# A change to a kernel

A Trainium2 kernel in raw Bass. Each change is traced through the code before it is run; then its result is given, and at the end why.

## The inputs

From the reference program:

~~~python
kernel_name = 'mk_sandwich_d1_jaxref_r4_72d827'
_drawn_inputs = setup_inputs
def setup_inputs(seed: int=0):
    np.random.seed(seed)
    _w = jnp.asarray
    def _L0_attn_setup():
        import jax, jax.numpy as jnp
        import numpy as np
        D_MODEL = 256
        NUM_HEADS = 16
        D_H = D_MODEL // NUM_HEADS
        BATCH, SEQ = (4, 512)
        key = jax.random.key(seed)
        kx, kq, kk, kv, ko = jax.random.split(key, 5)
        sigma = (2.0 / (D_MODEL + D_MODEL)) ** 0.5
        def trunc(k):
            return jax.random.truncated_normal(k, -3.0, 3.0, (D_MODEL, D_MODEL), dtype=jnp.float32) * sigma
        return {'x': jax.random.normal(kx, (BATCH, SEQ, D_MODEL), dtype=jnp.float32), 'Wq': trunc(kq), 'Wk': trunc(kk), 'Wv': trunc(kv), 'Wo': trunc(ko)}
    _L0_attn_in = _L0_attn_setup()
    def _L0_ffn_setup():
        import jax, jax.numpy as jnp
        import numpy as np
        ALPHA = 1.702
        LIMIT = 7.0
        TOP_K = 2
        key = jax.random.key(seed)
        ks = jax.random.split(key, 4)
        B, S, H, E, I = (2, 256, 256, 8, 512)
        return {'hidden_states': jax.random.normal(ks[0], (B, S, H), jnp.float32), 'router_weight': jax.random.normal(ks[1], (E, H), jnp.float32), 'router_bias': jnp.zeros((E,), jnp.float32), 'gate_up_proj': jax.random.normal(ks[2], (E, H, 2 * I), jnp.float32) * 0.02, 'gate_up_bias': jnp.zeros((E, 2 * I), jnp.float32), 'down_proj': jax.random.normal(ks[3], (E, I, H), jnp.float32) * 0.02, 'down_bias': jnp.zeros((E, H), jnp.float32)}
    _L0_ffn_in = _L0_ffn_setup()
    _d = {'L0_attn_x': _L0_attn_in['x'], 'L0_attn_Wq': _L0_attn_in['Wq'], 'L0_attn_Wk': _L0_attn_in['Wk'], 'L0_attn_Wv': _L0_attn_in['Wv'], 'L0_attn_Wo': _L0_attn_in['Wo'], 'L0_ffn_router_weight': _L0_ffn_in['router_weight'], 'L0_ffn_router_bias': _L0_ffn_in['router_bias'], 'L0_ffn_gate_up_proj': _L0_ffn_in['gate_up_proj'], 'L0_ffn_gate_up_bias': _L0_ffn_in['gate_up_bias'], 'L0_ffn_down_proj': _L0_ffn_in['down_proj'], 'L0_ffn_down_bias': _L0_ffn_in['down_bias']}
    _x0 = _d['L0_attn_x']
    _d['L0_attn_x'] = jax.random.normal(jax.random.fold_in(jax.random.key(seed), 1), (8, 1024, 256), dtype=_x0.dtype)
    del _x0
    return _d
def setup_inputs(seed=0):
    import zlib
    import numpy as np
    out = dict(_drawn_inputs(seed))
    spreads = {'L0_ffn_router_bias': (0.0, 0.486),
     'L0_ffn_gate_up_bias': (0.0, 0.1),
     'L0_ffn_down_bias': (0.0, 0.1)}
    factors = {}
    for name, (base, spread) in spreads.items():
        noise = np.random.default_rng([zlib.crc32(name.encode()), seed]).standard_normal(out[name].shape)
        drawn = base * np.exp(spread * noise) if base else spread * noise
        out[name] = jnp.asarray(drawn.astype(out[name].dtype))
    for name, factor in factors.items():
        out[name] = (out[name] * factor).astype(out[name].dtype)
    return out
~~~

## The kernel

This version passes the check below. Parts that the changes do not touch are left out, as marked.

~~~python
from contextlib import ExitStack
import concourse.bass as bass
from concourse import mybir
ALU = mybir.AluOpType
ACT = mybir.ActivationFunctionType
AX = mybir.AxisListType
F32 = mybir.dt.float32
BF16 = mybir.dt.bfloat16
I32 = mybir.dt.int32
U32 = mybir.dt.uint32
P = 128
QUAD = 32
B, S, D = 8, 1024, 256
T = B * S
H, DH = 16, 16
KT = D // P
HALF = 512
# ... lines 18 to 20 left out
E, I = 8, 512
# ... lines 22 to 31 left out
TILES = T * TOPK // P + E
# ... lines 33 to 56 left out
def due(starts, offset, slot):
    return [n for n, start in enumerate(starts) if start + offset == slot]
def attention_layer(nc, x, wq_t, wk_t, wv_t, wo_t, router_t, router_bias, qk_parts, v_aug, o_t, rden, x1, xs, acc, consts, ident_b, after,
                    kept, expert_weights, w_dn_in, biases_in):
    HEADS, QUADS = B * H, B * H // 4
    SETS, AHEAD = 3, 6
    MAXC = [(i, k0, min(HALF, (i + 1) * P - k0)) for i in range(SB) for k0 in range(0, (i + 1) * P, HALF)]
    EXPC = [(j, q0 := max(j * P, bank * HALF), (bank + 1) * HALF - q0)
            for bank in range(2) for j in range(SB) if j * P < (bank + 1) * HALF]
    NM, NE = len(MAXC), len(EXPC)
    FIRST = sum(q0 < HALF for j, q0, w in EXPC)
    RS, RE, RP, RJ = 3, 3, 16, 4
    ROWS_AT, HIGH_AT = 7, 3
    LOWEST = -3.0e38
    DIAGONAL = [c for c, (j, q0, w) in enumerate(EXPC) if q0 == j * P]
    ND = len(DIAGONAL)
    PAIRS, PER = T // 256, 4
    WIDE = 2 * P
# ... lines 75 to 89 stand in the diff
    iota_e = consts["iota_e"]
    with ExitStack() as ctx:
        def sb(name, shape, dt=F32):
            return ctx.enter_context(nc.sbuf_tensor(name, shape, dt))
        def sem(name):
            return ctx.enter_context(nc.semaphore(name))
        space, w_dn, b_dn, b_gu, gate_up_bias, down, down_bias = expert_weights
        w_qk = space[:, 0:1024].rearrange("p (k n) -> p k n", k=KT)
        w_v = space[:, 1024:1536].rearrange("p (k n) -> p k n", k=KT)
        ax = space[:, 1536:2560].rearrange("p (u c d) -> p u c d", u=2, c=2)
        xn = space[:, 2560:3072].rearrange("p (c d) -> p c d", c=2)
        xn_t = space[:, 3072:4096].rearrange("p (u k t) -> p u k t", u=2, k=KT)
# ... lines 102 to 116 left out
        a_stats = sb("a_stats", [P, 2, 6])
# ... lines 118 to 122 left out
        w_o = sb("w_o", [P, KT, D])
        w_r = sb("w_r", [P, KT, E])
        bias_r = sb("bias_r", [P, E])
        o_in = sb("o_in", [P, 2, KT, WIDE])
        den = sb("den", [P, 2, H * WIDE // P])
        rd_in = sb("rd_in", [P, 2, KT, WIDE])
        cx = sb("c_x", [P, 2, 2, D])
        y = sb("c_y", [P, 2, 2, D])
        x1_sb = sb("x1_sb", [P, 2, 2, D])
        h = sb("c_h", [P, 2, 2 * PER, ROW])
        h_t = sb("h_t", [P, KT, WIDE])
        c_stats = sb("c_stats", [P, 2, 2, 6])
# ... lines 135 to 139 left out
        logits = sb("logits", [P, 2, 2 * PER, E])
        top = sb("top", [P, 2, 2 * PER, E])
        top_at = sb("top_at", [P, 2, 2 * PER, E], U32)
# ... lines 143 to 159 left out
        step = sb("step", [P, E])
# ... lines 161 to 163 left out
        ps_s = ctx.enter_context(nc.psum_tensor("ps_s", [P, RS, HALF], F32))
        ps_e = ctx.enter_context(nc.psum_tensor("ps_e", [P, RE, HALF], F32))
        ps_o = ctx.enter_context(nc.psum_tensor("ps_o", [P, HALF], F32))
        ps_w = ctx.enter_context(nc.psum_tensor("ps_w", [P, HALF], F32))
# ... lines 168 to 175 left out
        qkv_w_in, v_ones = sem("qkv_w_in"), sem("v_ones")
        ax_in = [sem(f"ax_in{u}") for u in range(2)]
        a_st, a_agg, a_varred, a_negated, a_rooted, a_shifted = (sem("a_" + n) for n in ("st", "agg", "var", "neg", "root", "shift"))
        a_xn, a_tps, a_xt, a_qk, a_p1, a_r1, a_p2, a_p3, a_v, a_vout = (sem("a_" + n) for n in (
# ... lines 180 to 184 left out
        den_in, rd_out, rd_loads, cx_in = ([sem(f"{n}{u}") for u in range(2)] for n in ("den_in", "rd_out", "rd_loads", "cx_in"))
        c_den, c_on, c_w, c_raw, c_st, c_agg, c_varred, c_negated, c_rooted, c_shifted = (sem("c_" + n) for n in (
            "den", "on", "w", "raw", "st", "agg", "var", "neg", "root", "shift"))
        c_yn, c_x1, c_hn, c_tps, c_ht, c_r, c_lg, c_top, c_ix = (sem("c_" + n) for n in (
# ... lines 189 to 195 left out
        x_v = x.rearrange("b (j c p) d -> (b j) p c d", c=2, p=P)
# ... lines 197 to 209 left out
        def _(sp):
# ... lines 211 to 224 left out
            for j, w in enumerate((wq_t, wk_t)):
                sp.dma_start(w_qk[:, :, j * D:(j + 1) * D], w.rearrange("(k p) n -> p k n", p=P)).then_inc(qkv_w_in, 16)
            sp.dma_start(w_v, wv_t.rearrange("(k p) n -> p k n", p=P)).then_inc(qkv_w_in, 16)
            sp.dma_start(w_o[:], wo_t.rearrange("(k p) n -> p k n", p=P)).then_inc(c_weights_in, 16)
            sp.dma_start(w_r[:], router_t.rearrange("(k p) n -> p k n", p=P)).then_inc(c_weights_in, 16)
            sp.dma_start(bias_r[:], router_bias.rearrange("(a e) -> a e", a=1).broadcast_to([P, E])).then_inc(c_weights_in, 16)
            sp.wait_ge(blank_set, 1)
            sp.dma_start(acc[0:P], blank[:, 0:D]).then_inc(acc_zero, 16)
            sp.dma_start(xs[DUMMY:DUMMY + SPARE * P].rearrange("(c p) d -> p c d", p=P),
# ... lines 234 to 244 stand in the diff
                        sp.dma_start(qk_parts[b, m // 2, m % 2, :, :, j * WIDE:(j + 1) * WIDE].rearrange("z p t -> p z t"),
                                     parts[:, u, :, m]).then_inc(qk_out[u], 16)
                    sp.wait_ge(a_vout, a + 1)
                    sp.dma_start(v_aug[b, :, :, 2 * j:2 * j + 2].rearrange("s p c h d -> p s (c h d)"),
                                 vout[:, u].rearrange("p s c h d -> p s (c h d)")).then_inc(v_out[u], 16)
                if g == BEGIN:
                    for u in range(2):
                        sp.wait_ge(qk_out[u], EARLY // 2 * Q_STORES * 16)
                        sp.wait_ge(v_out[u], EARLY // 2 * 16)
                    for early in range(SETS):
                        load_heads(early)
                    for early in range(SETS):
                        load_values(early)
                for r in due(C_AT, -6, g):
# ... lines 259 to 264 stand in the diff
                    sp.wait_ge(e_done, quad * NE * 4)
                    load_heads(quad + 2)
                if 0 <= quad < QUADS and c == 6:
                    sp.wait_ge(o_copied, 2 * quad + 1)
                    sp.dma_start(o_t[quad, :, 0:HALF], ot[:, 0]).then_inc(o_out[0], 16)
                if 0 < quad <= QUADS and c == 2:
                    sp.wait_ge(o_copied, 2 * quad)
                    sp.dma_start(o_t[quad - 1, :, HALF:S], ot[:, 1]).then_inc(o_out[1], 16)
                    if quad + 2 < QUADS:
                        for u in range(2):
                            sp.wait_ge(v_out[u], ((quad + 2) // 4 + 1) * PER // 2 * 16)
                        load_values(quad + 2)
# ... lines 277 to 283 stand in the diff
                        sp.wait_ge(rd_out[u], r // 2 * 16)
                    sp.dma_start(den[:, u], den_v[b, j]).then_inc(den_in[u], 16)
                    if r >= 2:
# ... lines 287 to 303 stand in the diff
                    for u in range(2):
                        sp.wait_ge(qk_out[u], PAIRS // 2 * Q_STORES * 16)
                        sp.wait_ge(v_out[u], PAIRS // 2 * 16)
                    sp.wait_ge(a_v, PAIRS)
# ... lines 308 to 324 left out
        def _(pool):
# ... lines 326 to 330 left out
            def third(a, m):
                u, n = a % 2, 2 * a + m
                pool.wait_ge(a_p2, n + 1)
                pool.tensor_tensor(parts[:, u, 2, 2 * m:2 * m + 2], rest[:, m], parts[:, u, 1, 2 * m:2 * m + 2],
                                   ALU.subtract).then_inc(a_p3, 1)
            for g in SLOTS:
# ... lines 337 to 343 left out
                head, part = divmod(g - BEGIN, HEAD_SLOTS)
# ... lines 345 to 348 left out
                if part == 2 and 1 <= head <= HEADS:
                    n = head - 1
# ... lines 351 to 357 stand in the diff
                        pool.wait_ge(a_xn, a - 1)
                    pool.tensor_tensor(a_var[:, u], a_mv[:, u, :, 1], consts["eps"][:, 0:2], ALU.add).then_inc(a_varred, 1)
                    pool.tensor_tensor(a_minus[:, u], a_mv[:, u, :, 0], consts["minus"][:, 0:2], ALU.mult).then_inc(a_negated, 1)
                    pool.wait_ge(a_varred, a + 1)
                    pool.tensor_tensor(a_rstd[:, u], a_var[:, u], consts["power"][:, 0:2], ALU.pow).then_inc(a_rooted, 1)
# ... lines 363 to 378 stand in the diff
                        if r >= 2:
                            pool.wait_ge(c_yn if k == 0 else c_hn, r - 1)
                        pool.tensor_tensor(c_var[:, k, u], c_mv[:, k, u, :, 1], consts["eps"][:, 0:2], ALU.add).then_inc(c_varred, 1)
                        pool.tensor_tensor(c_minus[:, k, u], c_mv[:, k, u, :, 0], consts["minus"][:, 0:2], ALU.mult).then_inc(c_negated, 1)
                        pool.wait_ge(c_varred, n + 1)
                        pool.tensor_tensor(c_rstd[:, k, u], c_var[:, k, u], consts["power"][:, 0:2], ALU.pow).then_inc(c_rooted, 1)
# ... lines 385 to 391 stand in the diff
                    if r >= 2:
# ... lines 393 to 398 stand in the diff
                    if k == 0:
                        pool.wait_ge(g_slots, n + 1)
                    pool.indirect_dma_start(out=xs, out_offset=bass.IndirectOffsetOnAxis(slot_i[:, half, first * TOPK + k:first * TOPK + k + 1], 0),
                                            in_=h[:, half, first + k // TOPK], in_offset=None).then_inc(scattered[half], 16)
        @block.vector
        def _(dve):
# ... lines 405 to 431 left out
            def remainder(a, m):
                u, n = a % 2, 2 * a + m
                bank = ps_s[:, m] if a < EARLY else ps_w[:]
                dve.wait_ge(a_p1, n + 1)
                if n >= 2:
                    dve.wait_ge(a_p3, n - 1)
                dve.tensor_tensor(rest[:, m], bank.rearrange("p (w t) -> p w t", w=2), parts[:, u, 0, 2 * m:2 * m + 2],
                                  ALU.subtract).then_inc(a_r1, 1)
            def choose(n, q):
                half, first, tiles = ring_of(n)
                rows = slice(first, first + tiles)
                mine = h[:, half, rows]
                if q == 0:
                    dve.wait_ge(c_ix, GROUPS[n][-1] + 1)
                    if n >= 1:
                        dve.wait_ge(g_ex, n)
                    dve.tensor_tensor(diff[:, 0:tiles], top[:, half, rows], top[:, half, rows, 0:1].broadcast_to([P, tiles, E]),
                                      ALU.subtract).then_inc(g_ex_in, 1)
                    dve.tensor_copy(at_f[:, 0:tiles], top_at[:, half, rows, 0:TOPK]).then_inc(g_at, 1)
                elif q == 1:
                    dve.wait_ge(g_at, n + 1)
                    if n >= 1:
                        dve.wait_ge(g_prod, n)
                    for k in range(TOPK):
                        last = dve.tensor_tensor(hot[:, 0:tiles, k], iota_e.unsqueeze(1).broadcast_to([P, tiles, E]),
                                                 at_f[:, 0:tiles, k:k + 1].broadcast_to([P, tiles, E]), ALU.is_equal)
                    last.then_inc(g_hot, 1)
                elif q == 2:
                    dve.wait_ge(g_hot, n + 1)
                    dve.tensor_tensor(sels[tiles][:, 0:tiles], hot[:, 0:tiles, 0], hot[:, 0:tiles, 1], ALU.add).then_inc(g_sel, 1)
            def place(n, q):
                half, first, tiles = ring_of(n)
                rows = slice(first, first + tiles)
                mine = h[:, half, rows]
                b = GROUPS[n][0] // PER
                if q == 0:
                    dve.wait_ge(g_k, n + 1)
                    if n >= 1:
                        dve.wait_ge(g_prod, n)
                    dve.tensor_tensor(pos[:, 0:tiles], ps_w[:, 0:tiles * E].rearrange("p (c e) -> p c e", e=E),
                                      base.unsqueeze(1).broadcast_to([P, tiles, E]), ALU.add).then_inc(g_pos, 1)
                    dve.wait_ge(g_pos, n + 1)
                    dve.tensor_tensor(base, base, ps_w[:, tiles * E:(tiles + 1) * E], ALU.add).then_inc(g_base, 1)
                elif q == 1:
                    for k in range(TOPK):
                        last = dve.tensor_tensor(prod[:, 0:tiles, k], hot[:, 0:tiles, k], pos[:, 0:tiles], ALU.mult)
                    last.then_inc(g_prod, 1)
                    dve.wait_ge(g_ex, n + 1)
                    dve.reduce_sum(total[:, 0:tiles], ex[:, 0:tiles], AX.X).then_inc(g_total, 1)
                elif q == 2:
                    dve.wait_ge(g_prod, n + 1)
                    dve.reduce_sum(slot_f[:, 0:tiles * TOPK], prod[:, 0:tiles].rearrange("p c k e -> p (c k) e"), AX.X).then_inc(g_slot_f, 1)
                    dve.wait_ge(g_total, n + 1)
                    dve.reciprocal(rtotal[:, 0:tiles], total[:, 0:tiles]).then_inc(g_rtotal, 1)
                elif q == 3:
                    dve.tensor_copy(mine[:, :, D + 2:D + 4], at_f[:, 0:tiles])
                    dve.tensor_scalar(mine[:, :, D + 4], consts["place"][:, first:first + tiles], float(b * S), None, ALU.add)
                    dve.wait_ge(g_rtotal, n + 1)
                    dve.tensor_tensor(mine[:, :, D:D + 2], ex[:, 0:tiles, 0:TOPK],
                                      rtotal[:, 0:tiles].unsqueeze(2).broadcast_to([P, tiles, TOPK]), ALU.mult).then_inc(g_row, 1)
                    dve.wait_ge(g_slot_f, n + 1)
                    dve.tensor_copy(slot_i[:, half, first * TOPK:(first + tiles) * TOPK], slot_f[:, 0:tiles * TOPK]).then_inc(g_slots, 1)
            for g in SLOTS:
                for s in range(4):
                    m = (g - BEGIN) * 4 + s
                    if 0 <= m < HEADS * NM + NM and m % NM == ROWS_AT and m >= NM:
                        max_rows(m // NM - 1)
# ... lines 499 to 510 stand in the diff
                                dve.wait_ge(a_shifted, a - 1)
# ... lines 512 to 518 stand in the diff
                                if r >= 2:
                                    dve.wait_ge(c_shifted, MOMENTS.index((r - 2, k)) + 1)
# ... lines 521 to 584 stand in the diff
            mark.on(dve.tensor_tensor(count[:], base, consts["region"], ALU.subtract))
            mark.wait(dve)
            mark.on(dve.tensor_tensor(above[:], count[:].unsqueeze(2).broadcast_to([P, E, T // P]),
                                      consts["tile_at"][:, 0:T // P].unsqueeze(1).broadcast_to([P, E, T // P]), ALU.is_gt))
# ... lines 589 to 610 left out
        def _(act):
# ... lines 612 to 631 left out
            def first_part(a, m):
                u, n = a % 2, 2 * a + m
                bank = ps_s[:, m] if a < EARLY else ps_w[:]
# ... lines 635 to 642 left out
            for g in SLOTS:
                quad, c = divmod(g, NE)
                for s in range(4):
                    if 0 <= g + 1 < NE * QUADS:
                        exponential(g + 1, s)
                    head, m = divmod((g - BEGIN) * 4 + s, NM)
                    if m == HIGH_AT and 1 <= head <= HEADS:
                        high(head - 1)
                    if s == 1:
                        if 0 <= quad < QUADS and c == FIRST + 1:
# ... lines 653 to 659 stand in the diff
                            bank = ps_e[:, 0] if a < EARLY else ps_w[:]
                            act.activation(xn_t[:, a % 2], bank.rearrange("p (k t) -> p k t", k=KT), ACT.Copy).then_inc(a_xt, 1)
                        for a in due(A_AT, 2, g):
                            first_part(a, 0)
                        for a in due(A_AT, 3, g):
                            second_part(a, 0)
                        for a in due(A_AT, 4, g):
# ... lines 667 to 669 left out
                        for a in due(A_AT, 6, g):
                            u = a % 2
                            act.wait_ge(a_v, a + 1)
                            if a >= 2:
                                act.wait_ge(v_out[u], a // 2 * 16)
                            bank = ps_s[:, 2] if a < EARLY else ps_w[:]
                            for t in range(2):
# ... lines 677 to 683 stand in the diff
                                act.wait_ge(a_tps, a)
                            for t in range(2):
                                last = act.activation(xn[:, t], ax[:, u, t], ACT.Identity, bias=a_shift[:, u, t:t + 1],
                                                      scale=a_rstd[:, u, t:t + 1])
                            last.then_inc(a_xn, 1)
                        for r in due(C_AT, 1, g):
                            bank = ps_w[:] if r < LATE else ps_s[:, r % 2]
                            act.wait_ge(c_w, r + 1)
# ... lines 692 to 698 stand in the diff
                                last = act.activation(y[:, u, t], y[:, u, t], ACT.Identity, bias=c_shift[:, 0, u, t:t + 1],
                                                      scale=c_rstd[:, 0, u, t:t + 1])
                            last.then_inc(c_yn, 1)
                        for r in due(C_AT, 11, g):
                            u, b = r % 2, r // PER
                            act.wait_ge(c_shifted, MOMENTS.index((r, 1)) + 1)
                            if r % PER == 0 and b >= 2:
                                act.wait_ge(scattered[b % 2], scatters_before(b) * 16)
                            for t in range(2):
                                last = act.activation(h[:, b % 2, r % PER * 2 + t, 0:D], x1_sb[:, u, t], ACT.Identity,
                                                      bias=c_shift[:, 1, u, t:t + 1], scale=c_rstd[:, 1, u, t:t + 1])
                            last.then_inc(c_hn, 1)
                        for r in due(C_AT, 14, g):
                            bank = ps_w[:] if r < LATE else ps_e[:, r % 2]
                            act.wait_ge(c_tps, r + 1)
# ... lines 714 to 720 stand in the diff
                                act.wait_ge(g_row, n)
                            act.activation(ex[:, 0:tiles], diff[:, 0:tiles], ACT.Exp).then_inc(g_ex, 1)
        @block.tensor
        def _(pe):
            used = []
            def bank_free():
                if used:
                    pe.wait_ge(*used[-1])
            def max_scores(m):
                head, c = divmod(m, NM)
                i, k0, w = MAXC[c]
                slot = head % (SETS * 4)
# ... lines 733 to 744 left out
            def exp_scores(g, s):
                quad, c = divmod(g, NE)
                slot = quad % SETS * 4 + s
# ... lines 748 to 772 left out
            def turn_over(a):
                bank = ps_e[:, 0] if a < EARLY else ps_w
                if a >= EARLY:
                    bank_free()
                    used.append((a_xt, a + 1))
                pe.wait_ge(a_xn, a + 1)
                for k in range(KT):
# ... lines 780 to 817 stand in the diff
                else:
                    bank = ps_s[:, u]
                    if r == LATE:
# ... lines 821 to 834 stand in the diff
                    bank_free()
                    used.append((c_ht, r + 1))
                else:
                    bank = ps_e[:, r % 2]
                    if r == LATE:
                        pe.wait_ge(e_done, NE * QUADS * 4)
                    elif r >= LATE + 2:
                        pe.wait_ge(c_ht, r - 1)
                pe.wait_ge(c_hn, r + 1)
                b, t0 = r // PER, r % PER * 2
                for k in range(KT):
                    for t in range(2):
# ... lines 847 to 861 stand in the diff
                bank_free()
                used.append((g_base, n + 1))
                pe.wait_ge(g_sel, n + 1)
                pe.matmul(ps_w[:, 0:(tiles + 1) * E], consts["before_b"], sel[:, 0:tiles + 1].rearrange("p c e -> p (c e)"), start=True, stop=False)
                for f in range(tiles):
                    last = pe.matmul(ps_w[:, (f + 1) * E:(tiles + 1) * E].rearrange("p (c e) -> p c e", e=E), consts["ones_b"],
                                     sel[:, f:f + 1].broadcast_to([P, tiles - f, E]), start=False, stop=(f == tiles - 1))
                last.then_inc(g_k, 1)
            for g in SLOTS:
# ... lines 871 to 875 left out
                for s in range(4):
                    m = (g - BEGIN) * 4 + s
                    if 0 <= m < HEADS * NM:
                        max_scores(m)
                    if NM <= m < HEADS * NM + NM and m % NM == ROWS_AT:
# ... lines 881 to 904 stand in the diff
    with ExitStack() as ctx:
        def sb(name, shape, dt=F32):
            return ctx.enter_context(nc.sbuf_tensor(name, shape, dt))
        def sem(name):
            return ctx.enter_context(nc.semaphore(name))
# ... lines 910 to 914 left out
        place = sb("place", [P, TILES + 3], I32)
# ... lines 916 to 1071 left out
            def turn_rows(u):
                for k in range(KT):
                    last = pe.transpose(ps_x[:, k], xin[:, u, k * P:(k + 1) * P], consts["ident"])
                last.then_inc(xt_ps, 1)
# ... lines 1076 to 1100 left out
def combine_stage(nc, acc, x1, x1_in, out):
    STEPS = 2 * B
    RA, RO = 6, 3
    with ExitStack() as ctx:
        def sb(name, shape, dt=F32):
            return ctx.enter_context(nc.sbuf_tensor(name, shape, dt))
        def sem(name):
            return ctx.enter_context(nc.semaphore(name))
# ... lines 1109 to 1178 left out
def ffn_attention_kernel(nc, x, wq_t, wk_t, wv_t, wo_t, router_t, router_bias, gate_up, gate_up_bias, down, down_bias,
                         const32, const16, out):
    def scratch(name, shape, dt=F32):
        return nc.dram_tensor(name, shape, dt, kind="Internal").ap()
# ... lines 1183 to 1185 left out
    rden = scratch("rden", [T // 256, H, 256])
# ... lines 1187 to 1197 left out
        space = sb("space", [P, E * KI * D + E * D + E * 2 * KI])
# ... lines 1199 to 1213 left out
        x1_sb = sb("x1_all", [P, T // P, D])
# ... lines 1215 to 1223 left out
    index = np.arange(P)
# ... lines 1225 to 1234 left out
    after = index[None, :] > index[:, None]
# ... lines 1236 to 1262 left out
~~~

## The check

Each version is built for the chip and then run in the instruction-level simulator with its race detector on. The run must end, and the outputs must be finite and agree with the reference within bounds. A version can fail by a data race, a semaphore race, a deadlock, NaN or inf, wrong values, a read of memory that it has not written, or a refusal by the build. The simulator fills memory that was never written with NaN and refuses most reads of bytes that still belong to an earlier tile. The race detector takes semaphore waits and drains, with what follows from them, as order. Queue order serves between TensorE's matmuls and transposes, except in the row-tile case below; on another engine it does not order a compute instruction's write after an earlier compute instruction's read, whatever the distance. It also counts as data races, when nothing orders them, two engines on one PSUM bank and 32-partition quadrant, reads included; two matmuls from different row tiles of one tiling mode into one bank and quadrant; and two Pool instructions in which different Q7 cores both read or both write the same 16 partitions, the cores being counted from each operand's start partition. A wait on an engine's compute instruction covers its earlier compute instructions. Most reads of SBUF or PSUM bytes last written under another tensor's name are refused, padding included.

## Change 1, to the kernel above

~~~diff
--- before.py
+++ after.py
@@ -75,15 +75,22 @@
     HEAD_SLOTS = NM // 4
     BEGIN = -AHEAD * HEAD_SLOTS
     EARLY = 4
-    A_AT = [BEGIN - 17 + 3 * a for a in range(EARLY)] + [BEGIN - 5, BEGIN + 7] + [NE * (a - 6) for a in range(6, PAIRS)]
+    A_AT = [BEGIN - 17 + 3 * a for a in range(EARLY)] + [BEGIN - 5, BEGIN + 2] + [NE * (a - 6) - 4 for a in range(6, PAIRS)]
+    FIRST_EVEN = 6
     LATE = PAIRS - PER
-    C_AT = [NE * (r + 4) + 6 for r in range(LATE)] + [NE * QUADS + d for d in (4, 7, 12, 15)]
+    C_AT = [NE * (r + 4) + 3 for r in range(LATE)] + [NE * QUADS + d for d in (4, 7, 12, 15)]
     GROUPS = [range(PER * b, PER * b + PER) for b in range(B - 1)] + [range(LATE, LATE + 2), range(LATE + 2, PAIRS)]
     G_AT = [C_AT[pairs[-1]] for pairs in GROUPS]
     SCATTERS = [(n, k) for n, pairs in enumerate(GROUPS) for k in range(len(pairs) * 2 * TOPK)]
-    S_AT = [G_AT[n] + 21 + k * (1 if n >= B - 1 else 2) for n, k in SCATTERS]
+    STEADY = range(B - 1)
+    EVEN = [30 + d for turn in range(0, 4 * NE, NE) for d in (turn, turn + 6, turn + 7, turn + 9, turn + 10)]
+    S_AT = [G_AT[n] + (EVEN[k] if n in STEADY else 22 + k) for n, k in SCATTERS]
     SLOTS = range(A_AT[0] - 6, max(S_AT) + 2)
-    MOMENTS = [(r, k) for slot, k, r in sorted((C_AT[r] + 6 * k, k, r) for r in range(PAIRS) for k in range(2))]
+    MOMENTS = [(r, k) for slot, k, r in sorted((C_AT[r] + 3 + 6 * k, k, r) for r in range(PAIRS) for k in range(2))]
+    def groups_due(steady, late, slot):
+        return [n for n, start in enumerate(G_AT) if start + (steady if n in STEADY else late) == slot]
+    def pairs_due(early, steady, slot):
+        return [n for n, start in enumerate(A_AT) if start + (early if n < FIRST_EVEN else steady) == slot]
     LOADS = 12
     Q_STORES = 4
     base, table, expert_f = kept
@@ -234,11 +241,11 @@
                          blank[:, 0:ROW].unsqueeze(1).broadcast_to([P, SPARE, ROW])).then_inc(acc_zero, 16)
             for g in SLOTS:
                 quad, c = divmod(g, NE)
-                for a in due(A_AT, -1, g):
+                for a in pairs_due(-1, -9, g):
                     if a + 2 < PAIRS:
                         sp.wait_ge(a_xn, a + 1)
                         sp.dma_start(ax[:, a % 2], x_v[a + 2]).then_inc(ax_in[a % 2], 16)
-                for a in due(A_AT, 8, g):
+                for a in due(A_AT, 9, g):
                     u, b, j = a % 2, a // PER, a % PER
                     sp.wait_ge(a_p3, 2 * a + 2)
                     for m in range(4):
@@ -259,6 +266,16 @@
                     u, b, j = r % 2, r // PER, r % PER
                     sp.wait_ge(c_den, r + 1)
                     sp.dma_start(rden[r].rearrange("h (c t) -> (h c) t", c=P // H), den[:, u]).then_inc(rd_out[u], 16)
+                for r in due(C_AT, -5, g):
+                    u = r % 2
+                    sp.wait_ge(rd_out[u], (r // 2 + 1) * 16)
+                    if r >= 2:
+                        sp.wait_ge(c_on, r - 1)
+                    for t in range(KT):
+                        sp.dma_start(rd_in[:, u, t], rden[r, t * 8:(t + 1) * 8].unsqueeze(1).broadcast_to([8, DH, WIDE])).then_inc(rd_loads[u], 16)
+                    if r >= 2:
+                        sp.wait_ge(c_x1, r - 1)
+                    sp.dma_start(cx[:, u], x_v[r]).then_inc(cx_in[u], 16)
                 if 0 < quad and quad + 2 < QUADS and c == 0:
                     for u in range(2):
                         sp.wait_ge(qk_out[u], ((quad + 2) // 4 + 1) * PER // 2 * Q_STORES * 16)
@@ -277,7 +294,7 @@
                 if 2 <= quad < 10 and c == 10:
                     sp.dma_start(acc_v[:, (quad - 2) * 2:(quad - 1) * 2],
                                  blank[:, 0:1024].unsqueeze(1).broadcast_to([P, 2, 1024])).then_inc(acc_zero, 16)
-                for r in due(C_AT, -9, g):
+                for r in due(C_AT, -8, g):
                     u, b, j = r % 2, r // PER, r % PER
                     sp.wait_ge(o_out[j // 2], (4 * b + 4) * 16)
                     if r >= 2:
@@ -287,17 +304,7 @@
                         sp.wait_ge(c_w, r - 1)
                     for t in range(KT):
                         sp.dma_start(o_in[:, u, t], o_v[b, j, t]).then_inc(o_loads[u], 16)
-                for r in due(C_AT, -4, g):
-                    u = r % 2
-                    sp.wait_ge(rd_out[u], (r // 2 + 1) * 16)
-                    if r >= 2:
-                        sp.wait_ge(c_on, r - 1)
-                    for t in range(KT):
-                        sp.dma_start(rd_in[:, u, t], rden[r, t * 8:(t + 1) * 8].unsqueeze(1).broadcast_to([8, DH, WIDE])).then_inc(rd_loads[u], 16)
-                    if r >= 2:
-                        sp.wait_ge(c_x1, r - 1)
-                    sp.dma_start(cx[:, u], x_v[r]).then_inc(cx_in[u], 16)
-                for r in due(C_AT, 8, g):
+                for r in due(C_AT, 9, g):
                     sp.wait_ge(c_x1, r + 1)
                     sp.dma_start(x1_v[r], x1_sb[:, r % 2]).then_inc(x1_out[r % 2], 16)
                 if g == NE * 27:
@@ -351,7 +358,7 @@
                     slot = n % (SETS * 4)
                     pool.wait_ge(rows_sb, n + 1)
                     pool.dma_start(qs[ROWS:ROWS_M, slot], mrow[:]).then_inc(rows_in, 16)
-                for a in due(A_AT, -4, g):
+                for a in pairs_due(-4, -14, g):
                     u = a % 2
                     pool.wait_ge(a_agg, a + 1)
                     if a >= 2:
@@ -363,16 +370,12 @@
                     pool.wait_ge(a_negated, a + 1)
                     pool.wait_ge(a_rooted, a + 1)
                     pool.tensor_tensor(a_shift[:, u], a_minus[:, u], a_rstd[:, u], ALU.mult).then_inc(a_shifted, 1)
-                for a in due(A_AT, 4, g):
-                    third(a, 0)
-                for a in due(A_AT, 6, g):
-                    third(a, 1)
-                for r in due(C_AT, -2, g):
+                for r in due(C_AT, -3, g):
                     u = r % 2
                     pool.wait_ge(o_loads[u], (r // 2 + 1) * KT * 16)
                     pool.wait_ge(rd_loads[u], (r // 2 + 1) * KT * 16)
                     pool.tensor_tensor(o_in[:, u], o_in[:, u], rd_in[:, u], ALU.mult).then_inc(c_on, 1)
-                for k, offset in enumerate((3, 9)):
+                for k, offset in enumerate((5, 10)):
                     for r in due(C_AT, offset, g):
                         u, n = r % 2, MOMENTS.index((r, k))
                         pool.wait_ge(c_agg, n + 1)
@@ -385,7 +388,7 @@
                         pool.wait_ge(c_negated, n + 1)
                         pool.wait_ge(c_rooted, n + 1)
                         pool.tensor_tensor(c_shift[:, k, u], c_minus[:, k, u], c_rstd[:, k, u], ALU.mult).then_inc(c_shifted, 1)
-                for r in due(C_AT, 6, g):
+                for r in due(C_AT, 7, g):
                     u = r % 2
                     pool.wait_ge(c_yn, r + 1)
                     pool.wait_ge(cx_in[u], (r // 2 + 1) * 16)
@@ -393,6 +396,10 @@
                         pool.wait_ge(x1_out[u], r // 2 * 16)
                         pool.wait_ge(c_hn, r - 1)
                     pool.tensor_tensor(x1_sb[:, u], y[:, u], cx[:, u], ALU.add).then_inc(c_x1, 1)
+                for a in due(A_AT, 3, g):
+                    third(a, 0)
+                for a in due(A_AT, 6, g):
+                    third(a, 1)
                 for i in due(S_AT, 0, g):
                     n, k = SCATTERS[i]
                     half, first, tiles = ring_of(n)
@@ -499,12 +506,65 @@
                     if 0 <= m < HEADS * NM:
                         maximum(m)
                     if s == 0:
-                        for n in due(G_AT, 16, g):
+                        for r in due(C_AT, -6, g):
+                            u = r % 2
+                            dve.wait_ge(den_in[u], (r // 2 + 1) * 16)
+                            dve.reciprocal(den[:, u], den[:, u]).then_inc(c_den, 1)
+                        for n in groups_due(19, 19, g):
                             choose(n, 0)
-                        for n in due(G_AT, 18, g):
+                    if s == 1:
+                        for n in groups_due(22, 19, g):
+                            choose(n, 1)
+                        for n in groups_due(27, 21, g):
                             place(n, 0)
-                    if s == 1:
-                        for a in due(A_AT, -5, g):
+                        for a in pairs_due(-6, -16, g):
+                            dve.wait_ge(ax_in[a % 2], (a // 2 + 1) * 16)
+                            if a >= 1:
+                                dve.wait_ge(a_agg, a)
+                            for t in range(2):
+                                last = dve.bn_stats(a_stats[:, t], ax[:, a % 2, t])
+                            last.then_inc(a_st, 1)
+                        for r in due(C_AT, 3, g):
+                            dve.wait_ge(c_raw, r + 1)
+                            if r >= 1:
+                                dve.wait_ge(c_agg, MOMENTS.index((r - 1, 0)) + 1)
+                            for t in range(2):
+                                last = dve.bn_stats(c_stats[:, 0, t], y[:, r % 2, t])
+                            last.then_inc(c_st, 1)
+                        for r in due(C_AT, 9, g):
+                            dve.wait_ge(c_x1, r + 1)
+                            if r >= 1:
+                                dve.wait_ge(c_agg, MOMENTS.index((r - 1, 1)) + 1)
+                            for t in range(2):
+                                last = dve.bn_stats(c_stats[:, 1, t], x1_sb[:, r % 2, t])
+                            last.then_inc(c_st, 1)
+                        for r in due(C_AT, 17, g):
+                            half, t = r // PER % 2, r % PER * 2
+                            dve.wait_ge(c_lg, r + 1)
+                            for c in range(t, t + 2):
+                                last = dve.max(top[:, half, c], logits[:, half, c])
+                            last.then_inc(c_top, 1)
+                        for r in due(C_AT, 18, g):
+                            half, t = r // PER % 2, r % PER * 2
+                            dve.wait_ge(c_top, r + 1)
+                            for c in range(t, t + 2):
+                                last = dve.max_index(top_at[:, half, c], top[:, half, c], logits[:, half, c])
+                            last.then_inc(c_ix, 1)
+                    if s == 2:
+                        for n in groups_due(25, 19, g):
+                            choose(n, 2)
+                        for n in groups_due(27, 21, g):
+                            place(n, 1)
+                        for n in groups_due(28, 21, g):
+                            place(n, 2)
+                        for n in groups_due(29, 21, g):
+                            place(n, 3)
+                    if s == 3:
+                        for a in due(A_AT, 2, g):
+                            remainder(a, 0)
+                        for a in due(A_AT, 4, g):
+                            remainder(a, 1)
+                        for a in pairs_due(-5, -15, g):
                             u = a % 2
                             dve.wait_ge(a_st, a + 1)
                             if a >= 2:
@@ -512,7 +572,7 @@
                             for t in range(2):
                                 last = dve.bn_aggr(a_mv[:, u, t], a_stats[:, t])
                             last.then_inc(a_agg, 1)
-                        for k, offset in enumerate((2, 8)):
+                        for k, offset in enumerate((4, 9)):
                             for r in due(C_AT, offset, g):
                                 u, n = r % 2, MOMENTS.index((r, k))
                                 dve.wait_ge(c_st, n + 1)
@@ -521,64 +581,11 @@
                                 for t in range(2):
                                     last = dve.bn_aggr(c_mv[:, k, u, t], c_stats[:, k, t])
                                 last.then_inc(c_agg, 1)
-                        for r in due(C_AT, 15, g):
+                        for r in due(C_AT, 16, g):
                             half, t = r // PER % 2, r % PER * 2
                             dve.wait_ge(c_r, r + 1)
                             dve.tensor_tensor(logits[:, half, t:t + 2], ps_w[:, 0:2 * E].rearrange("p (c e) -> p c e", e=E),
                                               bias_r[:].unsqueeze(1).broadcast_to([P, 2, E]), ALU.add).then_inc(c_lg, 1)
-                        for n in due(G_AT, 16, g):
-                            choose(n, 1)
-                        for n in due(G_AT, 18, g):
-                            place(n, 1)
-                    if s == 2:
-                        for r in due(C_AT, 15, g):
-                            half, t = r // PER % 2, r % PER * 2
-                            dve.wait_ge(c_lg, r + 1)
-                            for c in range(t, t + 2):
-                                last = dve.max(top[:, half, c], logits[:, half, c])
-                            last.then_inc(c_top, 1)
-                        for n in due(G_AT, 16, g):
-                            choose(n, 2)
-                        for n in due(G_AT, 18, g):
-                            place(n, 2)
-                    if s == 3:
-                        for a in due(A_AT, 2, g):
-                            remainder(a, 0)
-                        for a in due(A_AT, 4, g):
-                            remainder(a, 1)
-                        for a in due(A_AT, -6, g):
-                            dve.wait_ge(ax_in[a % 2], (a // 2 + 1) * 16)
-                            if a >= 1:
-                                dve.wait_ge(a_agg, a)
-                            for t in range(2):
-                                last = dve.bn_stats(a_stats[:, t], ax[:, a % 2, t])
-                            last.then_inc(a_st, 1)
-                        for r in due(C_AT, -7, g):
-                            u = r % 2
-                            dve.wait_ge(den_in[u], (r // 2 + 1) * 16)
-                            dve.reciprocal(den[:, u], den[:, u]).then_inc(c_den, 1)
-                        for r in due(C_AT, 1, g):
-                            dve.wait_ge(c_raw, r + 1)
-                            if r >= 1:
-                                dve.wait_ge(c_agg, MOMENTS.index((r - 1, 0)) + 1)
-                            for t in range(2):
-                                last = dve.bn_stats(c_stats[:, 0, t], y[:, r % 2, t])
-                            last.then_inc(c_st, 1)
-                        for r in due(C_AT, 7, g):
-                            dve.wait_ge(c_x1, r + 1)
-                            if r >= 1:
-                                dve.wait_ge(c_agg, MOMENTS.index((r - 1, 1)) + 1)
-                            for t in range(2):
-                                last = dve.bn_stats(c_stats[:, 1, t], x1_sb[:, r % 2, t])
-                            last.then_inc(c_st, 1)
-                        for r in due(C_AT, 15, g):
-                            half, t = r // PER % 2, r % PER * 2
-                            dve.wait_ge(c_top, r + 1)
-                            for c in range(t, t + 2):
-                                last = dve.max_index(top_at[:, half, c], top[:, half, c], logits[:, half, c])
-                            last.then_inc(c_ix, 1)
-                        for n in due(G_AT, 18, g):
-                            place(n, 3)
             dve.wait_ge(g_base, len(GROUPS))
             dve.tensor_copy(zero_at[:], base).then_inc(zero_at_ready, 1)
             mark = Marks(chain, 0)
@@ -653,7 +660,8 @@
                             head_out(quad, 0)
                         if 0 < quad <= QUADS and c == 1:
                             head_out(quad - 1, 1)
-                        for a in due(A_AT, 1, g):
+                    if s == 2:
+                        for a in due(A_AT, 0, g):
                             act.wait_ge(a_tps, a + 1)
                             if a >= 2:
                                 act.wait_ge(a_v, a - 1)
@@ -677,7 +685,7 @@
                                 last = act.activation(vout[:, u, :, t, :, 0:DH],
                                                       bank[:, t * D:(t + 1) * D].rearrange("p (s h d) -> p s h d", s=4, h=4), ACT.Copy)
                             last.then_inc(a_vout, 1)
-                        for a in due(A_AT, -2, g):
+                        for a in pairs_due(-2, -10, g):
                             u = a % 2
                             act.wait_ge(a_shifted, a + 1)
                             if a >= 1:
@@ -692,7 +700,7 @@
                             if r >= 2:
                                 act.wait_ge(c_x1, r - 1)
                             act.activation(y[:, r % 2], w_view(bank), ACT.Copy).then_inc(c_raw, 1)
-                        for r in due(C_AT, 5, g):
+                        for r in due(C_AT, 6, g):
                             u = r % 2
                             act.wait_ge(c_shifted, MOMENTS.index((r, 0)) + 1)
                             for t in range(2):
@@ -714,7 +722,7 @@
                             if r >= 1:
                                 act.wait_ge(c_r, r)
                             act.activation(h_t[:], bank.rearrange("p (k t) -> p k t", k=KT), ACT.Copy).then_inc(c_ht, 1)
-                        for n in due(G_AT, 17, g):
+                        for n in groups_due(20, 20, g):
                             tiles = len(GROUPS[n]) * 2
                             act.wait_ge(g_ex_in, n + 1)
                             if n >= 1:
@@ -780,38 +788,43 @@
                     for t in range(2):
                         last = pe.transpose(bank[:, k * WIDE + t * P:k * WIDE + (t + 1) * P], xn[:, t, k * P:(k + 1) * P], consts["ident"])
                 last.then_inc(a_tps, 1)
-            def q_or_k(a, m):
+            def q_or_k(a, m, steps):
                 u, n = a % 2, 2 * a + m
                 bank = ps_s[:, m] if a < EARLY else ps_w
-                if m == 0:
-                    pe.wait_ge(a_xt, a + 1)
-                if n == 0:
-                    pe.wait_ge(qkv_w_in, 48)
-                if a >= EARLY:
-                    bank_free()
-                    used.append((a_r1, n + 1))
-                elif a >= 1:
-                    pe.wait_ge(a_r1, n - 1)
-                for w in range(2):
-                    for k in range(KT):
-                        last = pe.matmul(bank[:, w * WIDE:(w + 1) * WIDE], w_qk[:, k, (2 * m + w) * P:(2 * m + w + 1) * P], xn_t[:, u, k],
-                                         start=(k == 0), stop=(k == KT - 1))
-                last.then_inc(a_qk, 1)
-            def values(a):
+                if steps[0] == 0:
+                    if m == 0:
+                        pe.wait_ge(a_xt, a + 1)
+                    if n == 0:
+                        pe.wait_ge(qkv_w_in, 48)
+                    if a >= EARLY:
+                        bank_free()
+                        used.append((a_r1, n + 1))
+                    elif a >= 1:
+                        pe.wait_ge(a_r1, n - 1)
+                for step in steps:
+                    w, k = divmod(step, KT)
+                    last = pe.matmul(bank[:, w * WIDE:(w + 1) * WIDE], w_qk[:, k, (2 * m + w) * P:(2 * m + w + 1) * P], xn_t[:, u, k],
+                                     start=(k == 0), stop=(k == KT - 1))
+                if steps[-1] == 3:
+                    last.then_inc(a_qk, 1)
+            def values(a, t):
                 bank = ps_s[:, 2] if a < EARLY else ps_w
-                if a >= EARLY:
-                    bank_free()
-                    used.append((a_vout, a + 1))
-                elif a >= 1:
-                    pe.wait_ge(a_vout, a)
-                for t in range(2):
-                    for k in range(KT):
-                        last = pe.matmul(bank[:, t * D:(t + 1) * D], xn_t[:, a % 2, k, t * P:(t + 1) * P], w_v[:, k],
-                                         start=(k == 0), stop=(k == KT - 1))
-                last.then_inc(a_v, 1)
-            def project(r):
+                if t == 0:
+                    if a >= EARLY:
+                        bank_free()
+                        used.append((a_vout, a + 1))
+                    elif a >= 1:
+                        pe.wait_ge(a_vout, a)
+                for k in range(KT):
+                    last = pe.matmul(bank[:, t * D:(t + 1) * D], xn_t[:, a % 2, k, t * P:(t + 1) * P], w_v[:, k],
+                                     start=(k == 0), stop=(k == KT - 1))
+                if t == 1:
+                    last.then_inc(a_v, 1)
+            def project(r, t):
                 u = r % 2
-                if r < LATE:
+                if t == 1:
+                    bank = ps_w if r < LATE else ps_s[:, u]
+                elif r < LATE:
                     bank = ps_w
                     bank_free()
                     used.append((c_raw, r + 1))
@@ -821,14 +834,15 @@
                         pe.wait_ge(s_cmax, HEADS * NM)
                     elif r >= LATE + 2:
                         pe.wait_ge(c_raw, r - 1)
-                if r == 0:
+                if r == 0 and t == 0:
                     pe.wait_ge(c_weights_in, 48)
-                pe.wait_ge(c_on, r + 1)
-                for t in range(2):
-                    for k in range(KT):
-                        last = pe.matmul(bank[:, t * D:(t + 1) * D], o_in[:, u, k, t * P:(t + 1) * P], w_o[:, k],
-                                         start=(k == 0), stop=(k == KT - 1))
-                last.then_inc(c_w, 1)
+                if t == 0:
+                    pe.wait_ge(c_on, r + 1)
+                for k in range(KT):
+                    last = pe.matmul(bank[:, t * D:(t + 1) * D], o_in[:, u, k, t * P:(t + 1) * P], w_o[:, k],
+                                     start=(k == 0), stop=(k == KT - 1))
+                if t == 1:
+                    last.then_inc(c_w, 1)
             def turn_rows(r):
                 if r < LATE:
                     bank = ps_w
@@ -847,15 +861,16 @@
                         last = pe.transpose(bank[:, k * WIDE + t * P:k * WIDE + (t + 1) * P],
                                             h[:, b % 2, t0 + t, k * P:(k + 1) * P], consts["ident"])
                 last.then_inc(c_tps, 1)
-            def route(r):
-                pe.wait_ge(c_ht, r + 1)
-                bank_free()
-                used.append((c_lg, r + 1))
-                for t in range(2):
-                    for k in range(KT):
-                        last = pe.matmul(ps_w[:, t * E:(t + 1) * E], h_t[:, k, t * P:(t + 1) * P], w_r[:, k],
-                                         start=(k == 0), stop=(k == KT - 1))
-                last.then_inc(c_r, 1)
+            def route(r, t):
+                if t == 0:
+                    pe.wait_ge(c_ht, r + 1)
+                    bank_free()
+                    used.append((c_lg, r + 1))
+                for k in range(KT):
+                    last = pe.matmul(ps_w[:, t * E:(t + 1) * E], h_t[:, k, t * P:(t + 1) * P], w_r[:, k],
+                                     start=(k == 0), stop=(k == KT - 1))
+                if t == 1:
+                    last.then_inc(c_r, 1)
             def rank(n):
                 tiles = len(GROUPS[n]) * 2
                 sel = sels[tiles]
@@ -881,24 +896,39 @@
                         max_rows(m // NM - 1)
                     if 0 <= g + 1 < NE * QUADS:
                         exp_scores(g + 1, s)
+                    if s == 0:
+                        for n in groups_due(27, 20, g):
+                            rank(n)
+                        for a in due(A_AT, 4, g):
+                            q_or_k(a, 1, (1,))
+                    if s == 1:
+                        for a in due(A_AT, 0, g):
+                            turn_over(a)
+                        for a in due(A_AT, 1, g):
+                            q_or_k(a, 0, (0, 1))
+                        for a in due(A_AT, 2, g):
+                            q_or_k(a, 0, (2, 3))
+                        for a in due(A_AT, 4, g):
+                            q_or_k(a, 1, (2, 3))
+                        for a in due(A_AT, 5, g):
+                            values(a, 0)
+                        for a in due(A_AT, 6, g):
+                            values(a, 1)
+                        for r in due(C_AT, 0, g):
+                            project(r, 0)
+                        for r in due(C_AT, 1, g):
+                            project(r, 1)
+                        for r in due(C_AT, 14, g):
+                            turn_rows(r)
+                        for r in due(C_AT, 16, g):
+                            route(r, 1)
+                    if s == 2:
+                        for a in due(A_AT, 3, g):
+                            q_or_k(a, 1, (0,))
+                        for r in due(C_AT, 15, g):
+                            route(r, 0)
                 if 0 < g <= NE * QUADS:
                     weigh(g - 1)
-                for a in due(A_AT, 0, g):
-                    turn_over(a)
-                for a in due(A_AT, 1, g):
-                    q_or_k(a, 0)
-                for a in due(A_AT, 3, g):
-                    q_or_k(a, 1)
-                for a in due(A_AT, 5, g):
-                    values(a)
-                for r in due(C_AT, 0, g):
-                    project(r)
-                for r in due(C_AT, 13, g):
-                    turn_rows(r)
-                for r in due(C_AT, 14, g):
-                    route(r)
-                for n in due(G_AT, 17, g):
-                    rank(n)
 def expert_stage(nc, xs, acc, gate_up, w_dn, biases, loaded, consts, table, expert_f, load_x1):
     b_gu, b_dn = biases
     weights_in, biases_in = loaded
~~~

### Trace

1. The hunks in order.
   - Schedule constants: `A_AT` for a=5 moves from BEGIN+7 to BEGIN+2, and for a≥6 four slots earlier. `C_AT` moves from +6 to +3. `groups_due` and `pairs_due` are new, and `S_AT` and `MOMENTS` have new formulas.
   - sp: `ax` loads at (-1, -9); q/k and value stores from `due(A_AT, 8, g)` to `due(A_AT, 9, g)`; `rd_in`/`cx` loads moved up to -5; `o_in`/`den` loads at -8; `x1` stores at +9.
   - pool: moments at (5, 10), `c_on` at -3, `c_x1` at +7, `third` at 3 and 6.
   - DVE: the same blocks are redistributed over s and offsets, with stats on s1 and aggregates on s3.
   - ACT: `xn_t` copy at +0, the block now under `s == 2`, `a_xn` at (-2, -10), `c_yn` at +6, exponentials at +20.
   - PE: `q_or_k`, `values`, `project` and `route` are split into parts and issued inside the s loop; `turn_rows` at +14, `rank` at +27 or +20. `ps_w` is the shared bank.

2. Numbers. MAXC has 4·1 + 4·2 = 12 chunks and EXPC 4 + 8 = 12 chunks, so NM = NE = 12, HEAD_SLOTS = 3 and BEGIN = -18. `A_AT` = -35, -32, -29, -26, -23, -16, -4, 8, ... up to 296. `C_AT` = 51, 63, ..., 375, then 388, 391, 396, 399. `G_AT` = 87, ..., 375, 391, 399.

3. PE on `ps_w`, steady trip. A is 8 mod 12 and C is 3 mod 12. Can two users interleave inside a split group? `project` runs in slots 3 and 4, `turn_rows` in 5, `rank` in 6 at s0, `route` in 6 at s2 and 7 at s1, `turn_over` in 8, `q_or_k` in 9, 10, 11 and 0, `values` in 1 and 2. Each use starts with `bank_free()`, and its release is issued earlier: for example `place(n, 0)` on DVE in slot 6 s1 gives `g_base` before `route` at s2. The order is consistent on both sides. Each accumulation pair (k=0, then k=1) is finished before the next `start=True` in that bank, so the bit clearing that the Trainium skill's PSUM page describes destroys no open sum.

4. Early trips, a<4. `q_or_k(a, 1, (0,))` waits `a_r1` ≥ 2a, which `remainder(a-1, 1)` supplies at A+1. `turn_over(a+1)` waits `a_xn` ≥ a+2; that ACT instruction is issued after the `a_xt` copy of a, so `ps_e[:, 0]` has been read. This closes.

5. `MOMENTS` at the tail. Stats slots are 378, 384, 391, 394, 397, 399, 400, 402, 405, 408. The aggregates come at 379, 384, 392, 395, 397, then 400 (k=0 for r=30, then k=1 for r=29), 403, 405, 408. Pool at 401 also takes k=0 first. The three orders agree with the sorted list, so the counts of `c_st`, `c_agg` and `c_shifted` match.

6. sp at slot 391. Does the r=30 block with `sp.wait_ge(c_x1, r - 1)` hold back r=31's `den` load, which comes after it in the same slot? It does, and DVE's reciprocal for r=31 at 393 then stands still. `c_x1` ≥ 29 needs pool at 395, `c_yn` from ACT at 394, `c_shifted` from pool at 393 and `c_agg` from DVE at 392. Pool's `c_on` for r=30 at 393 needs only `o_in` and `rd_in`, which sp issues before that wait. None of these needs DVE at 393 or later, so there is no cycle.

7. Scatters: a steady group uses k = 0 to 15, so the last entry is `EVEN[15]` = 30+36 = 66. That is G+66, i.e. 102 slots after the batch's first C, against the next reuse of that `h` half at 96+11 = 107. The `scattered` wait precedes nothing that its own scatters need.

8. sp's store move: `for a in due(A_AT, 9, g)`. The early pairs store at -35+9 = -26, -23, -20 and -26+9 = -17. Which later sp line counts on them? The unchanged block in the same loop body:
   `if g == BEGIN:` / `sp.wait_ge(qk_out[u], EARLY // 2 * Q_STORES * 16)` / `sp.wait_ge(v_out[u], EARLY // 2 * 16)`.
   With EARLY = 4 and Q_STORES = 4, it asks for `qk_out[1]` ≥ 128 and `v_out[1]` ≥ 32 at g = -18.

9. Count `qk_out[1]` at that point. Only odd a raise it: a=1 at -23 and a=3 at -17. The store loop `for m in range(4)` gives 4·16 = 64 per pair. When sp reaches g = -18 it has issued a=1 only, which leaves `qk_out[1]` at 64 and `v_out[1]` at 16. The rest must come from a=3's stores, which sp itself issues at g = -17, behind the wait. For u=0, a=0 and a=2 are at -26 and -20, so that wait is met.

10. Did the old offset escape this? -26+8 = -18 equals BEGIN, and the store block stands above `if g == BEGIN:` in the body, so all 128 were issued first. Does the diff alter the BEGIN block, `EARLY` or the first four entries of `A_AT`? The hunk at 234 ends before it, the next begins at 259, and both shift lines by the same 7 from there, so nothing between them changed. `BEGIN - 17 + 3 * a` for a=3 is BEGIN-8, and BEGIN-8+9 = BEGIN+1. Could another engine raise `qk_out[1]`? Its printed increments are on these sp stores alone.

11. Consequence: sp stops at -18 for ever. `load_heads` and `load_values` for the first sets never issue, and PE's score matmuls have no heads to read. No data-dependent path frees sp.

12. Weighing: the pipeline before slot -18 (steps 3 and 4) shows no unordered access. The later reorderings hold in the places traced, though several wait lines are left out. The sp self-wait is certain on every schedule and is met near the start of the run. The forecast is a hang on `qk_out[1]`, stuck at 64 of 128.

Verdict before the run: it deadlocks (chance of passing: 3 in 100).

### Result

The version failed with a data race.

~~~text
RaceCondition: Single-core race (core 0)
WRITE(space) without proper synchronization with prior op READ(space) which is Pool instruction #27, but this WRITE is only synchronized with Pool instructions through #26.
Prior Instruction I-1757 :  PL TensorTensor wait:S[a_p2]>=2 out=[dt.bfloat16@space_set+12800:[[20608, 128], [1, 512]]] in=[dt.float32@space_set+4608:[[10304, 128], [1, 512]], dt.bfloat16@space_set+11776:[[20608, 128], [1, 512]]] op=AluOpType.subtract  update:S[a_p3]++1
Current Instruction I-4428 : DVE TensorTensor wait:S[a_p3]>=2 out=[dt.float32@space_set+4608:[[10304, 128], [1, 512]]] in=[dt.float32@ps_s_set+512:[[1536, 128], [1, 512]], dt.bfloat16@space_set+13824:[[20608, 128], [1, 512]]] op=AluOpType.subtract  update:S[a_r1]++1
~~~

## Trying a fix

The message says that DVE overwrites `rest[:, 1]` without being ordered after Pool's read. The read waits `a_p2` >= 2, so it is `third(0, 1)`; the write waits `a_p3` >= 2, so it is `remainder(1, 1)`. `A_AT` begins -35, -32. At slot -29 the changed Pool block issues `third(1, 0)` at offset 3 before `third(0, 1)` at offset 6. They are Pool #26 and #27, and #26 brings `a_p3` to 2. Moving the first offset from 4 to 3 made this tie. `a_p3` must rise in order of n, so the offset 6 loop goes first; that orders every early pair and keeps both offsets. The hidden stall of steps 8 to 11 also needs mending: a=3's store at -17 lies behind the wait at -18.

~~~diff
--- before.py
+++ after.py
@@ -246,5 +246,5 @@
                         sp.wait_ge(a_xn, a + 1)
                         sp.dma_start(ax[:, a % 2], x_v[a + 2]).then_inc(ax_in[a % 2], 16)
-                for a in due(A_AT, 9, g):
+                for a in pairs_due(8, 9, g):
                     u, b, j = a % 2, a // PER, a % PER
                     sp.wait_ge(a_p3, 2 * a + 2)
@@ -397,8 +397,8 @@
                         pool.wait_ge(c_hn, r - 1)
                     pool.tensor_tensor(x1_sb[:, u], y[:, u], cx[:, u], ALU.add).then_inc(c_x1, 1)
+                for a in due(A_AT, 6, g):
+                    third(a, 1)
                 for a in due(A_AT, 3, g):
                     third(a, 0)
-                for a in due(A_AT, 6, g):
-                    third(a, 1)
                 for i in due(S_AT, 0, g):
                     n, k = SCATTERS[i]
~~~

With the swap, `a_p3` >= 2a+2 implies that both thirds of pair a have ended, which `remainder` and the stores count on. `third(0, 1)` needs only `a_p2` >= 2, so going first closes no cycle. Stores of pairs below `FIRST_EVEN` return to offset 8, so a=3 stores at -18, above the BEGIN wait, and `qk_out[1]` can reach 128. Counts and space stay. The risk is a later fault in the rearranged steady or tail slots, where some waits are left out. Chance of passing: 77 in 100.

The patched version passed the check.

The run confirms that the two hunks together clear the reported race and that no hang follows, in the simulator only, as the patched version was not run on a chip. The swap cures the race: `a_p3` again rises in order of n, and both offsets stay. The store hunk answers the stall of steps 8 to 11 and gives up the new offset 9 for the six pairs below `FIRST_EVEN`. No run tested either hunk alone.

## Why change 1 failed

The rule is in the code: `dve.wait_ge(a_p3, n - 1)` only counts, so it means "all thirds up to n - 2 are done" only while Pool issues them in order of n.

Before the change, offsets 4 and 6 kept that order at a spacing of three slots: `third(1, 0)` fell in slot -28, after `third(0, 1)` in -29.

The hazard is real on a chip, since the Trainium skill's architecture page says engines synchronize only through semaphores; whether timing would expose it is not run.

The trace in hindsight. Step 1 lists Pool's `third` at 3 and 6, but no step traces the order in which its calls raise `a_p3`. Step 4 checked `a_r1` and `a_xn` for the early pairs and wrote "This closes", leaving out `a_p3`. Step 12's "no unordered access" before slot -18 rested on that.

Since 6 = 3 + 3, each early start three slots after another brings two `third` calls into one slot, and the order of the two printed loops decides. sp's `sp.wait_ge(a_p3, 2 * a + 2)` is miscounted the same way: for a = 0 it can be met without `third(0, 1)`, so a second race, on `parts`, is likely (not run); the swap in the patched version mends that count too.

The hang of steps 8 to 11 recounts correctly, but the failing run stopped at the race, so the hang was never run. The patched version lacks it, because the early stores are back at offset 8, in slot BEGIN for a = 3 and above the wait. The ranking was wrong: the racing write belongs to slot -28, before sp's wait at -18.

To carry over. When offsets move in a slot schedule with several pairs in flight, list the increments of each shared counting semaphore in the order in which the engine issues them over all pairs in flight, with program order deciding inside a slot, and check that this is still the order its waits count.
